# A change to a kernel

A Trainium2 kernel in raw Bass. Each change is traced through the code before it is run; then its result is given, and at the end why.

## The inputs

The reference program's inputs, by name, type and shape:

~~~text
x: float32 [4, 64, 256, 256]
L0_conv_kw1: float32 [1, 1, 8, 8, 2]
L0_conv_kw2: float32 [1, 1, 8, 8, 2]
L0_conv_qw1: float32 [1, 1, 8, 8, 2]
L0_conv_qw2: float32 [1, 1, 8, 8, 2]
L0_conv_vw1: float32 [1, 1, 8, 8, 2]
L0_conv_vw2: float32 [1, 1, 8, 8, 2]
L0_conv_mix_w1: float32 [1, 1, 32, 32, 2]
L0_conv_mix_w2: float32 [1, 1, 32, 32, 2]
L0_conv_mix_bias: float32 [1]
L0_conv_mix_skip_w: float32 [1, 1]
L0_conv_mix_skip_b: float32 [1]
L0_conv_mix_norm_w: float32 [1]
L0_conv_mix_norm_b: float32 [1]
L0_conv_norm1_w: float32 [1]
L0_conv_norm1_b: float32 [1]
L0_conv_an_w: float32 [1]
L0_conv_an_b: float32 [1]
L0_conv_norm2_w: float32 [1]
L0_conv_norm2_b: float32 [1]
L0_conv_mon_w: float32 [1]
L0_conv_mon_b: float32 [1]
~~~

## The kernel

This version passes the check below. Parts that the changes do not touch are left out, as marked.

~~~python
import numpy as np
from contextlib import ExitStack
import concourse.bass as bass
from concourse import mybir
B, IMGS, H, W = 4, 64, 256, 256
GROUPS, GW = 32, 8
HC = WC = 2
NU, NV = 64, 32
LU, LV = 17, 8
LOW = LU * LV
# ... lines 11 to 19 stand in the diff
SC_N1W, SC_N1B, SC_AW, SC_N2W, SC_K, SC_MW, SC_OW, SC_AB, SC_OB = range(SCALARS)
U_ORDER = np.concatenate([np.arange(-8, 9), np.arange(9, 32), np.arange(-32, -8)])
def place(image):
    return 4 * (image // 4) + 2 * (image % 2) + image // 2 % 2
def tables():
# ... lines 25 to 39 left out
    inv_h = np.tile(np.stack([np.cos(ang(u, h)), -np.sin(ang(u, h))], 1), (2, 1, 1))
    v, w = np.arange(NV), np.arange(W)
    both = np.where(v == 0, 1, 2)[:, None]
    inv_w = np.tile(np.concatenate([both * np.cos(ang(v, w)), -both * np.sin(ang(v, w))]), (2, 1))
    stand = np.arange(IMGS)
# ... lines 45 to 57 stand in the diff
    AX = mybir.AxisListType
    MUL, ADD, SUB = ALU.mult, ALU.add, ALU.subtract
    ctx = ExitStack()
    with ctx:
        def sb(name, shape, dt=F32):
            return ctx.enter_context(nc.sbuf_tensor(name, shape, dt))
        def sem(name):
            return ctx.enter_context(nc.semaphore(name))
        X = sb("X", [128, IMGS, HC, W])
# ... lines 67 to 73 stand in the diff
        INVH = sb("INVH", [128, 2, H])
        INVW = sb("INVW", [128, W])
        GROUP = sb("GROUP", [128, 16])
# ... lines 77 to 84 stand in the diff
        LW = sb("LW", [IMGS, 3, 2, LOW])
        LM = sb("LM", [IMGS, 2, LOW])
        OLOW = sb("OLOW", [IMGS, LOW])
        MIXR = sb("MIXR", [128, NV])
# ... lines 89 to 95 stand in the diff
        ALPHA = sb("ALPHA", [128, 2, 8, GROUPS])
# ... lines 97 to 102 stand in the diff
        sqf = SQ[0:IMGS, :, :].rearrange("p a n -> p (a n)")
        low3 = lambda ap, r: ap.rearrange("p (r n) -> p r n", r=r)
        QKV = sqf[:, 0:6 * LOW].rearrange("p (n r k) -> p n r k", n=3, r=2)
        TMP = sqf[:, 6 * LOW:10 * LOW].rearrange("p (n r k) -> p n r k", n=2, r=2)
        XL = low3(sqf[:, 10 * LOW:12 * LOW], 2)
        AT = low3(sqf[:, 12 * LOW:15 * LOW], 3)
# ... lines 109 to 122 stand in the diff
            return ctx.enter_context(nc.psum_tensor(name, [128, 512], F32))
        psY = [bank(f"psY{i}") for i in range(2)]
        psT = [bank(f"psT{i}") for i in range(2)]
# ... lines 126 to 132 stand in the diff
        tables_in = sem("tables_in")
        setup_vec = sem("setup_vec")
        setup_done = sem("setup_done")
        y_made = sem("y_made")
        y_kept = sem("y_kept")
        squared = sem("squared")
        q_summed = sem("q_summed")
# ... lines 140 to 146 stand in the diff
        scaled_w = sem("scaled_w")
        z_made = sem("z_made")
# ... lines 149 to 164 left out
        energy_part = sem("energy_part")
        products = sem("products")
        turned = sem("turned")
        energy_sum = sem("energy_sum")
        var_made = sem("var_made")
        root_made = sem("root_made")
        coef_made = sem("coef_made")
        coef_spread = sem("coef_spread")
        scl_kept = sem("scl_kept")
        c2_kept = sem("c2_kept")
        d_made = sem("d_made")
        d_turned = sem("d_turned")
        d_added = sem("d_added")
        s_ready = sem("s_ready")
# ... lines 179 to 184 left out
        def over(ap, dims):
            return bass.AP(ap.tensor, ap.offset, [list(ap.ap[0])] + dims)
# ... lines 187 to 190 left out
        def _(sp):
            def load(nb, q):
                sp.dma_start(Xf[:, 2 * q:2 * (q + 1), :],
                             x_v[nb, :, 2 * q:2 * (q + 1), :]).then_inc(load_done[q], 16)
            def store(b, q):
                sp.wait_ge(out_made, 64 * b + 2 * (q + 1))
                sp.dma_start(out_v[b, :, 2 * q:2 * (q + 1), :],
# ... lines 198 to 204 stand in the diff
            sp.dma_start(FWD[:, :, :].rearrange("p a n -> p (a n)"), t_fwd).then_inc(fwd_in, 16)
            for q in range(PAIRS):
# ... lines 207 to 223 left out
        def _(pe):
            mm = nc.tensor.matmul
            def forward(nb, p):
                pe.wait_ge(load_done[p], 16 * nb + 16)
                if not (isinstance(nb, int) and nb == 0 and p < 2):
                    pe.wait_ge(y_kept, 32 * nb + p - 1)
                for i in range(2):
                    for c in range(WC):
                        for a in range(HC):
                            last = mm(psY[p % 2][:, (2 * i + c) * 128:(2 * i + c + 1) * 128],
# ... lines 234 to 246 stand in the diff
                    pe.wait_ge(products, 8 * b + g - 2)
                for jj in range(2):
                    col = 64 * (2 * (q % 2) + jj)
                    both = Y[:, :, :, 4 * q + 2 * jj:4 * q + 2 * jj + 2, :].rearrange("p c k h u -> p c k (h u)")
                    for c in range(WC):
                        for k in range(2):
                            last = mm(over(psM[g % 3][:, col:col + 1], [[256, 2], [1, 64]]), both[:, c, k, :],
                                      over(GWR[:, c, k, 0, 0:1], [[NV, 2], [1, 2 * NV]]),
                                      start=(c, k) == (0, 0), stop=(c, k) == (1, 1))
# ... lines 256 to 263 stand in the diff
                    for h in range(2):
                        rows = slice(64 * h, 64 * (h + 1))
                        last = mm(psT[h][:, 0:H],
                                  S[rows, q, part, :, :].rearrange("p j n -> p (j n)"),
                                  INVH[rows, part, :], start=part == 0, stop=part == 1)
                last.then_inc(t_made, 1)
# ... lines 270 to 276 stand in the diff
                    for i in range(2):
                        rows = slice(64 * i, 64 * (i + 1))
                        last = mm(psP[(2 * s + i) % 3][:, W * a:W * (a + 1)], T[rows, s % 4, 128 * a:128 * (a + 1)],
# ... lines 280 to 295 stand in the diff
                    for c in range(WC):
                        last = mm(psZ[0:IMGS, 16 * n:16 * (n + 1)], Y[:, c, k, :, U0 + m],
                                  GWR[:, c, 0, k:k + 2, 0:LV], start=c == 0, stop=c == WC - 1)
                last.then_inc(z_made, 1)
                modes(b, 0)
                modes(b, 1)
                wait_alone(qk_ready, b + 1)
                for n in range(8):
                    o, size = (72, 64) if n // 4 else (0, 72)
                    src = QKV[:, (n % 4) // 2, n % 2, o:o + size]
                    last = nc.tensor.transpose(psQ[0:size, 64 * n:64 * (n + 1)], src, EYE[:, :])
                last.then_inc(qk_turned, 1)
                modes(b, 2)
                wait_alone(qk_kept, 2 * b + 2)
                for n in range(4):
                    size, q, k = ((72, n, 2 + n), (64, 2 + n, 4 + n))[n // 2]
                    last = mm(psB[0:IMGS, 256:320], QT[0:size, q, :], QT[0:size, k, :], start=n == 0, stop=n == 3)
                last.then_inc(logits_made, 1)
                modes(b, 3)
                modes(b, 4)
                wait_alone(probs_made, b + 1)
                nc.tensor.transpose(psB[0:IMGS, 320:384], PR[:, 0, :], EYE[:, :]).then_inc(probs_turned, 1)
                modes(b, 5)
# ... lines 319 to 365 stand in the diff
            with pe.Fori(1, B - 1) as b:
                attend(b)
# ... lines 368 to 371 left out
        def _(act):
            def keep_y(nb, p):
                act.wait_ge(y_made, 32 * nb + p + 1)
                i0 = place(2 * p)
                nc.scalar.activation(Y[:, :, :, i0:i0 + 3:2, :].rearrange("p c k i u -> p i (c k) u"),
                                     psY[p % 2][:, :].rearrange("p (i n u) -> p i n u", i=2, u=NU), ACT.Copy)\
                    .then_inc(y_kept, 1)
            def square(nb, n):
                act.wait_ge(load_done[n // 2], 16 * nb + 16)
                if not (isinstance(nb, int) and nb == 0 and n < RING):
                    act.wait_ge(q_summed, 64 * nb + n - RING + 1)
# ... lines 383 to 391 stand in the diff
                return nc.scalar.activation(S[:, q0:q1, 1, :, NV:NV + v1], S[:, q0:q1, 0, :, 0:v1], ACT.Copy, scale=-1.0)
            def turn_group(b, g):
# ... lines 394 to 406 stand in the diff
                act.wait_ge(ivar_made, 3 * b + 1)
                nc.scalar.activation(IM[:, 5:6], IM[:, 4:5], ACT.Sqrt).then_inc(iroot_made, 1)
                mode_powers(b, 0)
                act.wait_ge(qk_turned, b + 1)
                for n in range(2):
                    size = (72, 64)[n]
                    nc.scalar.activation(QT[0:size, 4 * n:4 * n + 4, :].rearrange("p n i -> p (n i)"),
                                         psQ[0:size, 256 * n:256 * (n + 1)], ACT.Copy).then_inc(qk_kept, 1)
                act.wait_ge(max_made, b + 1)
                nc.scalar.activation(PR[:, 0, :], psB[0:IMGS, 256:320], ACT.Exp, bias=IM[:, 8:9],
                                     scale=LOGIT_SCALE, accum_out=IM[:, 9:10]).then_inc(exp_made, 1)
                mode_powers(b, 1)
                act.wait_ge(probs_turned, b + 1)
                nc.scalar.activation(PR[:, 1, :], psB[0:IMGS, 320:384], ACT.Copy).then_inc(probs_kept, 1)
# ... lines 421 to 423 left out
                nc.scalar.activation(QKV[:, 0, :, :].rearrange("p r n -> p (r n)"), psA[0:IMGS, 0:2 * LOW], ACT.Square,
                                     accum_out=IM[:, 18:19])
                nc.scalar.activation(QKV[:, 1, 0, 0:2 * LU], psA[0:IMGS, 0:2 * LOW:LV], ACT.Square,
                                     accum_out=IM[:, 19:20]).then_inc(att_squared, 1)
                turn_group(b, 0)
                for m in range(2):
# ... lines 430 to 461 stand in the diff
                keep_y(0, p)
            attend(0)
# ... lines 464 to 469 left out
        @block.gpsimd
        def _(pool):
# ... lines 472 to 478 stand in the diff
                P.tensor_tensor(al, over(MR[:, 5, 0:1], [[0, 8], [1, GROUPS]]),
                                over(C2[:, 8 * g:8 * g + 1], [[1, 8], [0, GROUPS]]), MUL).then_inc(alpha_made, 1)
                pool.wait_ge(alpha_made, 16 * b + 2 * g + 1)
                P.tensor_tensor(al, al, over(ONES[:, 0:1], [[0, 8], [0, GROUPS]]), ADD).then_inc(alpha_made, 1)
                pool.wait_ge(alpha_made, 16 * b + 2 * g + 2)
            def scale_x(b, i):
                v = X[:, i, :, :].rearrange("p a (g j) -> p a g j", j=GW)
# ... lines 486 to 499 stand in the diff
                batch(b)
            batch(B - 1)
# ... lines 502 to 508 stand in the diff
                dve.wait_ge(link, Chain.base + Chain.n)
            def do(ins):
                ins.then_inc(link, 1)
                Chain.n += 1
            def step(ins):
                do(ins)
                wait_link()
            def tt(out, a, b, op):
                return V.tensor_tensor(out, a, b, op)
            def ts(out, a, s1, s2, op0, op1=None):
                return V.tensor_scalar(out, a, s1, s2, op0) if op1 is None else \
                    V.tensor_scalar(out, a, s1, s2, op0, op1)
            def stt(out, a, s, b, op0, op1):
                return V.scalar_tensor_tensor(out=out, in0=a, scalar=s, in1=b, op0=op0, op1=op1)
# ... lines 523 to 526 left out
            def setup(ins):
                ins.then_inc(setup_vec, 1)
                n_setup[0] += 1
# ... lines 530 to 535 stand in the diff
                setup(tt(KK[:, 0:1], KK[:, 0:1], SC[:, SC_N2W:SC_N2W + 1], MUL))
                setup(tt(KK[:, 1:2], k, k, MUL))
                setup(tt(KK[:, 2:3], KK[:, 0:1], k, MUL))
                setup(tt(KK[:, 3:4], mw, mw, MUL))
                setup(ts(KK[:, 3:4], KK[:, 3:4], EPS, None, ADD))
# ... lines 541 to 563 left out
            def low_tables():
                re, im_ = LM[:, 0, :], LM[:, 1, :]
                w2, w3 = tf[:, 0:LOW], tf[:, LOW:2 * LOW]
                col = lambda ap: ap.rearrange("p (u v) -> p u v", v=LV)[:, :, 0]
# ... lines 568 to 583 left out
                for r, op in enumerate((ADD, SUB)):
                    for n in (1, 2):
# ... lines 586 to 589 left out
                        setup(ts(col(w), w3[:, 0:LU], 0.5, None, MUL))
                setup(V.memset(LW[:, 2, :, 8 * LV:8 * LV + 1], 0.0))
# ... lines 592 to 602 stand in the diff
                s = S[:, 2 * g:2 * g + 2, 0, :, :].rearrange("p q j (r v) -> p q (j r) v", r=2)
                nat, rot = (psM[g % 3][:, 256 * t:256 * (t + 1)].rearrange("p (q n v) -> p q n v", q=2, v=NV)
                            for t in range(2))
                weights = lambda t: over(t[:, 0:1], [[0, 2], [0, 4], [1, NV]])
                do(tt(s, nat, weights(MIXR), MUL))
                do(tt(rot, rot, weights(MIXI), MUL))
                wait_link()
# ... lines 610 to 624 stand in the diff
                dve.wait_ge(groot_made, b + 1)
                step(V.reciprocal(r, rt))
                step(tt(OWN.rearrange("p (n c g) -> p n c g", n=2, c=WC),
                        over(MR[:, 0, 0:1], [[5 * GROUPS, 2], [16, WC], [1, 16]]),
                        over(GROUP[:, 0:1], [[0, 2], [0, WC], [1, 16]]), MUL))
                step(V.tensor_reduce(MW[:, 0:2, :].rearrange("p n c -> p (n c)"),
                                     OWN.rearrange("p (n g) -> p n g", g=16), AX.X, ADD))
                do(ts(MW[:, 2, :], MW[:, 0, :], float(H), None, MUL))
# ... lines 633 to 640 stand in the diff
                mr, rr = MR[0:IMGS, 0, 0:32], MR[0:IMGS, 5, 0:32]
                step(ts(t[0], mr, float(H * GW), None, MUL))
# ... lines 643 to 654 left out
                ts(im(4), im(2), 0.0, EPS, ALU.max, ADD).then_inc(ivar_made, 1)
# ... lines 656 to 706 left out
                ts(im(4), im(11), EPS, None, ADD).then_inc(ivar_made, 1)
# ... lines 708 to 711 left out
                step(V.reciprocal(im(13), im(5)))
                step(tt(im(13), im(13), sc(SC_AW), MUL))
                step(stt(im(14), im(11), im(13), im(15), MUL, ADD))
# ... lines 715 to 723 stand in the diff
                step(tt(TMP[:, 0, :, :], TMP[:, 0, :, :], over(OLOW[:, 0:1], [[0, 2], [1, LOW]]), MUL))
                do(V.tensor_reduce(im(30), cov, AX.X, ADD))
                do(ts(im(17), im(17), kk(1), None, MUL))
# ... lines 727 to 731 left out
                do(ts(im(23), im(16), kk(2), None, MUL))
                step(ts(im(24), im(16), sc(SC_N2W), None, MUL))
                step(tt(im(24), im(24), im(24), MUL))
                do(ts(im(24), im(24), kk(3), None, MUL))
# ... lines 736 to 757 stand in the diff
                do(ts(RC[:, 0:32], PAIR[:, :], im(31), im(16), MUL, MUL))
                wait_link()
                do(ts(im(34), im(32), im(29), im(22), MUL, MUL))
                do(ts(RC[:, 32:64], PAIR[:, :], im(33), None, MUL))
# ... lines 762 to 793 stand in the diff
                    dve.wait_ge(tables_in, 16 * TABLES)
                if p in setups:
                    setups[p]()
                sum_squares(0, p)
# ... lines 798 to 807 left out
def kernel(x, L0_conv_kw1, L0_conv_kw2, L0_conv_qw1, L0_conv_qw2, L0_conv_vw1, L0_conv_vw2, L0_conv_mix_w1,
# ... lines 809 to 813 left out
    def low(w1, w2):
        w1, w2 = np.asarray(w1)[0, 0], np.asarray(w2)[0, 0]
        rows = np.concatenate([w2, w1, np.zeros((1,) + w1.shape[1:], w1.dtype)])
        return rows.transpose(2, 0, 1).reshape(-1)
    low_w = np.concatenate([low(L0_conv_qw1, L0_conv_qw2), low(L0_conv_kw1, L0_conv_kw2),
# ... lines 819 to 843 left out
~~~

## The check

Each version is built for the chip and then run in the instruction-level simulator with its race detector on. The run must end, and the outputs must be finite and agree with the reference within bounds. A version can fail by a data race, a semaphore race, a deadlock, NaN or inf, wrong values, a read of memory that it has not written, or a refusal by the build. The simulator fills memory that was never written with NaN and refuses most reads of bytes that still belong to an earlier tile.

## Change 1, to the kernel above

~~~diff
--- before.py
+++ after.py
@@ -11,9 +11,12 @@
 U0 = 8
 PAIRS, QUADS, NG = IMGS // 2, IMGS // 4, IMGS // 8
 TABLES = 15
-LAG = 5
+LAG = 3
 RING = 4
-FIRST = 2
+QRING = 8
+SPLIT = 5
+WARM = 5
+PIECES = ((0, 2), (2, 2 * SPLIT), (2 * SPLIT, QUADS))
 EPS = 1e-5
 LOGIT_SCALE = float(64 * 64) * 64.0
 SCALARS = 9
@@ -45,13 +48,14 @@
     group_of = (p[:, None] // GW == np.arange(16)[None, :])
     side = (stand[:, None] // 2 % 2 == p[None, :] // 64)
     pair = (2 * (stand[:, None] // 4) + stand[:, None] % 2 == np.arange(PAIRS)[None, :])
-    rows = np.stack([p % 64 != NV, p % 64 == 0, -1.0 * (p % 64 == NV), p % 64 != U0, p < 64, p >= 64], 1)
+    rows = np.stack([p % 64 != NV, p % 64 == 0, -1.0 * (p % 64 == NV), p % 64 != U0, p < 64, p >= 64]
+                    + [p // 32 == i for i in range(4)], 1)
     f = lambda t: np.ascontiguousarray(t.reshape(t.shape[0], -1).astype(np.float32))
     return {"t_fwd": f(fwd), "t_w": f(gw), "t_inv_h": f(inv_h), "t_inv_w": f(inv_w),
             "t_group": f(group_of), "t_eye": f(np.eye(IMGS)), "t_side": f(side), "t_pair": f(pair),
-            "t_rows": f(rows), "t_pick": f(np.tile(np.arange(2 * IMGS - 1) == IMGS - 1, (128, 1)))}
+            "t_rows": f(rows), "t_sel": f(p[:, None] % GROUPS == np.arange(GROUPS)[None, :])}
 def spectral_block(nc, x, mix_re, mix_im, mix_mirror, low_w, low_mix, scalars,
-                   t_fwd, t_w, t_inv_h, t_inv_w, t_group, t_eye, t_side, t_pair, t_rows, t_pick, out):
+                   t_fwd, t_w, t_inv_h, t_inv_w, t_group, t_eye, t_side, t_pair, t_rows, t_sel, out):
     F32 = mybir.dt.float32
     ALU = mybir.AluOpType
     ACT = mybir.ActivationFunctionType
@@ -67,7 +71,7 @@
         Y = sb("Y", [128, WC, 2, IMGS, NU])
         SQ = sb("SQ", [128, RING, HC * W])
         T = sb("T", [128, 4, W])
-        QP = sb("QP", [128, RING, GROUPS])
+        QP = sb("QP", [128, QRING, GROUPS])
         FWD = sb("FWD", [128, HC, 128])
         GWT = sb("GWT", [128, WC, 2, 3, NV])
         GWR = sb("GWR", [128, WC, 2, 3, NV])
@@ -77,8 +81,8 @@
         EYE = sb("EYE", [IMGS, IMGS])
         SIDE = sb("SIDE", [IMGS, 128])
         PAIR = sb("PAIR", [IMGS, PAIRS])
-        ROWS = sb("ROWS", [128, 6])
-        PICK = sb("PICK", [128, 2 * IMGS - 1])
+        ROWS = sb("ROWS", [128, 10])
+        SEL = sb("SEL", [128, GROUPS])
         ONES = sb("ONES", [128, 128])
         SC = sb("SC", [128, SCALARS])
         KK = sb("KK", [128, 6])
@@ -89,7 +93,6 @@
         MIXI = sb("MIXI", [128, NV])
         OMEGA = sb("OMEGA", [128, NV])
         FP = sb("FP", [128, 32])
-        FPH = sb("FPH", [128, 32, 2])
         SCL = sb("SCL", [128, PAIRS])
         BIA = sb("BIA", [128, PAIRS])
         C2 = sb("C2", [128, IMGS])
@@ -97,6 +100,7 @@
         STA = sb("STA", [IMGS, 64])
         MR = sb("MR", [128, 6, GROUPS])
         MW = sb("MW", [128, 3, WC])
+        SUMS = sb("SUMS", [128, 3])
         IM = sb("IM", [IMGS, 36])
         Xf = X[:, :, :, :].rearrange("p i a w -> p i (a w)")
         S = Y[:, 0, 0, :, :].rearrange("p (q t j) n -> p q t j n", t=2, j=2)
@@ -109,14 +113,16 @@
         tf = T[0:IMGS, :, :].rearrange("p a n -> p (a n)")
         PR = tf[:, 0:2 * IMGS].rearrange("p (n i) -> p n i", n=2)
         XL2 = tf[:, 128:128 + 2 * LOW]
-        A = low3(tf[:, 400:400 + 2 * LOW], 2)
-        DM = low3(tf[:, 672:672 + 2 * LOW], 2)
         EARLY = tf[:, 400:528]
-        OWN = T[:, :, :].rearrange("p a n -> p (a n)")[:, 672:736]
-        RC = tf[:, 0:96]
-        E2 = tf[:, 128:192]
+        OWN, TOT, PAD = (T[:, 2, :][:, 160 + 32 * 0:224], T[:, 3, 0:64], T[:, 3, 64:128])
+        late = Y[0:IMGS, 1, :, 16:24, :].rearrange("p k i u -> p k (i u)")
+        A, MA = low3(late[:, 0, 0:2 * LOW], 2), low3(late[:, 1, 0:2 * LOW], 2)
+        D = late[:, :, 2 * LOW:3 * LOW]
+        spare = Y[:, 0, 1, 20:24, :].rearrange("p i u -> p (i u)")
+        RC, E2 = spare[0:IMGS, 0:96], spare[0:IMGS, 96:160]
+        FPH = spare[:, 160:224]
         af = ALPHA[:, :, :, :].rearrange("p s i g -> p (s i g)")
-        POW = af.rearrange("p (s j n) -> p s j n", s=2, j=4)
+        pow_of = lambda g: Y[:, 0, 1, 8 * g:8 * g + 4, :]
         MRE, MIM, MMIR = af[:, 0:NV], af[:, NV:2 * NV], af[:, 2 * NV:2 * NV + 2]
         QT = Y[:, 1, 1, 0:8, :]
         def bank(name):
@@ -126,7 +132,8 @@
         psP = [bank(f"psP{i}") for i in range(3)]
         psB = bank("psB")
         psM = [psY[0], psY[1], psP[2]]
-        psZ, psA, psQ, psD = psT[0], psT[1], psP[0], psP[2]
+        psZ, psA, psQ = psT[0], psT[1], psP[0]
+        psE = [psT[1], psB]
         load_done = [sem(f"load_done{q}") for q in range(PAIRS)]
         store_done = [sem(f"store_done{q}") for q in range(PAIRS)]
         fwd_in = sem("fwd_in")
@@ -140,7 +147,8 @@
         q_added = sem("q_added")
         link = sem("link")
         sums_made = sem("sums_made")
-        sums_kept = sem("sums_kept")
+        totals_in = sem("totals_in")
+        pad_made = sem("pad_made")
         totals_made = sem("totals_made")
         gvar_made = sem("gvar_made")
         groot_made = sem("groot_made")
@@ -198,7 +206,7 @@
                              Xf[:, 2 * q:2 * (q + 1), :]).then_inc(store_done[q], 16)
             flat = lambda t: t.rearrange("p r n -> p (r n)")
             small = [(GWT[:, :, :, :, :].rearrange("p a b n v -> p (a b n v)"), t_w), (flat(INVH[:, :, :]), t_inv_h),
-                     (INVW[:, :], t_inv_w), (GROUP[:, :], t_group), (EYE[:, :], t_eye), (PICK[:, :], t_pick),
+                     (INVW[:, :], t_inv_w), (GROUP[:, :], t_group), (EYE[:, :], t_eye), (SEL[:, :], t_sel),
                      (SIDE[:, :], t_side), (PAIR[:, :], t_pair), (ROWS[:, :], t_rows), (SC[:, :], scalars),
                      (MRE, mix_re), (MIM, mix_im), (MMIR, mix_mirror), (flat(LM[:, :, :]), low_mix),
                      (LW[:, :, :, :].rearrange("p n r k -> p (n r k)"), low_w)]
@@ -234,13 +242,10 @@
                                       X[:, 2 * p + i, a, c * 128:(c + 1) * 128], FWD[:, a, :],
                                       start=a == 0, stop=a == HC - 1)
                 last.then_inc(y_made, 1)
-            def add_squares(nb, p):
-                pe.wait_ge(q_summed, 64 * nb + 2 * p + 2)
-                for i in range(2):
-                    n = place(2 * p + i)
-                    last = mm(psB[0:IMGS, 32:64], PICK[:, IMGS - 1 - n:2 * IMGS - 1 - n], QP[:, (2 * p + i) % RING, :],
-                              start=p + i == 0, stop=2 * p + i == IMGS - 1)
-                last.then_inc(q_added, 1)
+            def add_squares(nb, k):
+                pe.wait_ge(q_summed, 64 * nb + 4 * k + 4)
+                quad = QP[:, 4 * (k % 2):4 * (k % 2) + 4, :].rearrange("p i g -> p (i g)")
+                mm(psB[:, 480 + k:481 + k], quad, ONES[:, 0:1], start=True, stop=True).then_inc(q_added, 1)
             def modes(b, q):
                 g = q // 2
                 if q % 2 == 0 and g >= 3:
@@ -256,8 +261,9 @@
                 if q % 2:
                     last.then_inc(modes_made, 1)
             def inverse_h(b, q):
-                if q in (0, FIRST):
-                    pe.wait_ge(s_ready, 2 * b + 1 + (q > 0))
+                for n, (q0, q1) in enumerate(PIECES):
+                    if q == q0:
+                        pe.wait_ge(s_ready, 3 * b + n + 1)
                 if q:
                     pe.wait_ge(t_kept, 32 * b + 2 * q)
                 for part in range(2):
@@ -270,7 +276,7 @@
             def inverse_w(b, s):
                 pe.wait_ge(t_kept, 32 * b + s + 1)
                 if s == 1:
-                    pe.wait_ge(d_added, 4 * b + 4)
+                    pe.wait_ge(products, 8 * b + 6)
                 if s:
                     pe.wait_ge(out_made, 64 * b + 2 * s - 1)
                 for a in range(HC):
@@ -280,16 +286,37 @@
                                   INVW[rows, :], start=True, stop=True)
                         if a == HC - 1:
                             last.then_inc(synth_made, 1)
-            def wait_alone(semaphore, count):
+            def wait_alone(semaphore, count, ps=psA):
                 pe.wait_ge(semaphore, count)
-                mm(psA[:, 0:1], ONES[0:64, :], ONES[0:64, 0:1], start=True, stop=True)
+                mm(ps[:, 0:1], ONES[0:64, :], ONES[0:64, 0:1], start=True, stop=True)
+            def energy(b, part):
+                pe.wait_ge(energy_part, 10 * b + (6, 10)[part])
+                mm(psE[part][0:IMGS, 496:497], FPH, ONES[:, 0:1],
+                   start=True, stop=True).then_inc(energy_sum, 1)
+            def spread(b, part):
+                pe.wait_ge(coef_made, 2 * b + part + 1)
+                mm(psE[part][:, 320:416], SIDE[:, :], RC, start=True, stop=True)
+                mm(psE[part][:, 416:480], ONES[0:IMGS, :], E2, start=True, stop=True).then_inc(coef_spread, 1)
+            def turn_low(b, part):
+                j0, j1 = (0, 4 * SPLIT) if part == 0 else (4 * SPLIT, 32)
+                wait_alone(d_made, 2 * b + part + 1, psB)
+                for r in range(2):
+                    for v in range(LV):
+                        vals = D[:, r, :].rearrange("p (u v) -> p u v", v=LV)[:, :, v]
+                        col = LV * r + v
+                        for h in range(2):
+                            last = mm(psB[64 * h:64 * h + LU, col:16 * (j1 - j0):16], vals, EYE[:, 2 * j0 + h:2 * j1:2],
+                                      start=True, stop=True)
+                last.then_inc(d_turned, 1)
             def attend(b):
-                pe.wait_ge(y_kept, 32 * b + 32)
+                pe.wait_ge(totals_in, b + 1)
+                mm(psZ[:, 288:352], ONES[:, :], TOT, start=True, stop=True).then_inc(totals_made, 1)
                 for c in range(WC):
-                    last = mm(psB[0:IMGS, 16 * c:16 * (c + 1)], Y[:, c, 0, :, U0], GROUP[:, :], start=True, stop=True)
-                last.then_inc(sums_made, 1)
-                pe.wait_ge(sums_kept, b + 1)
-                mm(psB[:, 64:128], ONES[0:IMGS, :], STA[:, :], start=True, stop=True).then_inc(totals_made, 1)
+                    mm(psQ[0:IMGS, 16 * c:16 * (c + 1)], Y[:, c, 0, :, U0], GROUP[:, :], start=True, stop=True)
+                pe.wait_ge(pad_made, b + 1)
+                mm(psQ[0:IMGS, 32:64], PAD, SEL[:, :], start=True, stop=True).then_inc(sums_made, 1)
+                for n in range(WARM):
+                    mm(psA[:, 0:256], ONES[:, :], FWD[:, :, :].rearrange("p a n -> p (a n)"), start=True, stop=True)
                 pe.wait_ge(scaled_w, 4 * b + 4)
                 for n in range(LU):
                     k, m = (0, n) if n < 9 else (1, n - 8)
@@ -319,47 +346,55 @@
                 wait_alone(probs_kept, b + 1)
                 mm(psA[0:IMGS, 0:2 * LOW], PR[:, 1, :], QKV[:, 2, :, :].rearrange("p r n -> p (r n)"),
                    start=True, stop=True).then_inc(att_made, 1)
-                for q in range(6, QUADS):
+                for q in range(6, 2 * SPLIT + 1):
                     modes(b, q)
-                pe.wait_ge(energy_part, 9 * b + 9)
-                mm(psB[0:IMGS, 448:449], FPH[:, :, :].rearrange("p j h -> p (j h)"), ONES[:, 0:1],
-                   start=True, stop=True).then_inc(energy_sum, 1)
-                pe.wait_ge(coef_made, b + 1)
-                mm(psB[:, 128:224], SIDE[:, :], RC, start=True, stop=True)
-                mm(psB[:, 384:448], ONES[0:IMGS, :], E2, start=True, stop=True).then_inc(coef_spread, 1)
-                wait_alone(d_made, b + 1)
-                for r in range(2):
-                    for v in range(LV):
-                        vals = DM[:, r, :].rearrange("p (u v) -> p u v", v=LV)[:, :, v]
-                        for h in range(2):
-                            last = mm(psD[64 * h:64 * h + LU, LV * r + v::2 * LV], vals, EYE[:, h::2],
-                                      start=True, stop=True)
-                last.then_inc(d_turned, 1)
+                energy(b, 0)
+                modes(b, 2 * SPLIT + 1)
+                spread(b, 0)
+                turn_low(b, 0)
+                modes(b, 2 * SPLIT + 2)
                 inverse_h(b, 0)
+                modes(b, 2 * SPLIT + 3)
             def produce(b, more):
-                for s in range(PAIRS + (LAG if more else 0)):
-                    if s % 2 and s + 1 < PAIRS:
-                        inverse_h(b, (s + 1) // 2)
-                    if more and s >= LAG:
-                        if s == LAG:
+                for u in range(QUADS + (LAG if more else 0)):
+                    new = more and u >= LAG
+                    if new:
+                        if u == LAG:
                             pe.wait_ge(products, 8 * b + 8)
-                        forward(b + 1, s - LAG)
-                    if s < PAIRS:
-                        inverse_w(b, s)
-                    if more and s >= LAG + 2:
-                        add_squares(b + 1, s - LAG - 2)
+                        forward(b + 1, 2 * (u - LAG))
+                        forward(b + 1, 2 * (u - LAG) + 1)
+                    if u == LAG:
+                        energy(b, 1)
+                    if u == LAG + 1:
+                        pe.wait_ge(var_made, 2 * b + 2)
+                    if u == LAG + 2:
+                        spread(b, 1)
+                    if u == LAG + 3:
+                        pe.wait_ge(c2_kept, 2 * b + 2)
+                        turn_low(b, 1)
+                    if u == LAG + 4:
+                        pe.wait_ge(d_added, 6 * b + 6)
+                    if new and u > LAG:
+                        add_squares(b + 1, u - LAG - 1)
+                    if u < QUADS:
+                        inverse_w(b, 2 * u)
+                        if u + 1 < QUADS:
+                            inverse_h(b, u + 1)
+                        inverse_w(b, 2 * u + 1)
+                    if u < 2:
+                        modes(b, 2 * SPLIT + 4 + u)
                 if more:
-                    add_squares(b + 1, PAIRS - 2)
-                    add_squares(b + 1, PAIRS - 1)
+                    add_squares(b + 1, QUADS - 1)
             pe.wait_ge(fwd_in, 16)
-            for p in range(PAIRS):
-                forward(0, p)
-                if p == 3:
+            for k in range(QUADS):
+                forward(0, 2 * k)
+                forward(0, 2 * k + 1)
+                if k == 2:
                     pe.wait_ge(tables_in, 16 * TABLES)
-                if p >= 3:
-                    add_squares(0, p - 3)
-            for p in range(PAIRS - 3, PAIRS):
-                add_squares(0, p)
+                if k >= 2:
+                    add_squares(0, k - 2)
+            for k in range(QUADS - 2, QUADS):
+                add_squares(0, k)
             pe.wait_ge(setup_done, 1)
             attend(0)
             produce(0, True)
@@ -383,9 +418,7 @@
                 nc.scalar.activation(SQ[:, n % RING, :], Xf[:, n, :], ACT.Square).then_inc(squared, 1)
             def mode_powers(b, g):
                 act.wait_ge(modes_made, 8 * b + g + 1)
-                if g >= 2:
-                    act.wait_ge(energy_part, 9 * b + g - 1)
-                nc.scalar.activation(POW[:, g % 2, :, :], psM[g % 3][:, 0:256].rearrange("p (j n) -> p j n", j=4),
+                nc.scalar.activation(pow_of(g), psM[g % 3][:, 0:256].rearrange("p (j n) -> p j n", j=4),
                                      ACT.Square).then_inc(powers, 1)
             def turn(q0, q1, v1):
                 nc.scalar.activation(S[:, q0:q1, 1, :, 0:v1], S[:, q0:q1, 0, :, NV:NV + v1], ACT.Copy)
@@ -394,13 +427,19 @@
                 act.wait_ge(products, 8 * b + g + 1)
                 turn(2 * g, 2 * g + 2, NV).then_inc(turned, 1)
             def keep_t(b, p):
-                if p == 0:
-                    act.wait_ge(scl_kept, 2 * b + 2)
+                if p in (0, 4 * SPLIT):
+                    act.wait_ge(scl_kept, 4 * b + (2 if p == 0 else 4))
                 act.wait_ge(t_made, 16 * b + p // 2 + 1)
                 if p >= 4:
                     act.wait_ge(synth_made, 64 * b + 2 * p - 6)
                 nc.scalar.activation(T[:, p % 4, :], psT[p % 2][:, 0:H], ACT.Identity,
                                      bias=BIA[:, p:p + 1], scale=SCL[:, p:p + 1]).then_inc(t_kept, 1)
+            def root(b, part):
+                act.wait_ge(var_made, 2 * b + part + 1)
+                nc.scalar.activation(IM[:, 29:30], IM[:, 28:29], ACT.Sqrt).then_inc(root_made, 1)
+            def low_piece(b, n):
+                act.wait_ge(d_added, 6 * b + 2 * n + 2)
+                turn(*PIECES[n], LV).then_inc(s_ready, 1)
             def attend(b):
                 act.wait_ge(gvar_made, b + 1)
                 nc.scalar.activation(MR[:, 4, :], MR[:, 3, :], ACT.Sqrt).then_inc(groot_made, 1)
@@ -430,32 +469,38 @@
                     act.wait_ge(ivar_made, 3 * b + 2 + m)
                     nc.scalar.activation(IM[:, 5 + 17 * m:6 + 17 * m], IM[:, 4:5], ACT.Sqrt).then_inc(iroot_made, 1)
                 turn_group(b, 1)
-                for g in range(3, NG):
+                for g in range(3, SPLIT):
                     mode_powers(b, g)
                     turn_group(b, g - 1)
-                turn_group(b, NG - 1)
-                act.wait_ge(var_made, b + 1)
-                nc.scalar.activation(IM[:, 29:30], IM[:, 28:29], ACT.Sqrt).then_inc(root_made, 1)
-                for n, (q0, q1) in enumerate(((0, FIRST), (FIRST, QUADS))):
-                    act.wait_ge(d_added, 4 * b + 2 * n + 2)
-                    turn(q0, q1, LV).then_inc(s_ready, 1)
-                    if n == 0:
-                        keep_t(b, 0)
-                        keep_t(b, 1)
+                turn_group(b, SPLIT - 1)
+                root(b, 0)
+                mode_powers(b, SPLIT)
+                low_piece(b, 0)
+                keep_t(b, 0)
+                keep_t(b, 1)
+                low_piece(b, 1)
+                turn_group(b, SPLIT)
+                mode_powers(b, SPLIT + 1)
             def produce(b, more):
-                for s in range(PAIRS + (LAG if more else 0)):
-                    new = more and s >= LAG
-                    turn = s % 2 and s + 1 < PAIRS
+                for u in range(QUADS + (LAG if more else 0)):
+                    new = more and u >= LAG
+                    if 0 < u < QUADS:
+                        keep_t(b, 2 * u)
+                        keep_t(b, 2 * u + 1)
+                    if u == 1:
+                        turn_group(b, SPLIT + 1)
+                    if u == 2:
+                        mode_powers(b, SPLIT + 2)
+                        turn_group(b, SPLIT + 2)
+                    if u == LAG + 1:
+                        root(b, 1)
+                    if u == LAG + 4:
+                        low_piece(b, 2)
                     if new:
-                        square(b + 1, 2 * (s - LAG))
-                    if turn:
-                        keep_t(b, s + 1)
-                    if new:
-                        square(b + 1, 2 * (s - LAG) + 1)
-                    if turn:
-                        keep_t(b, s + 2)
-                    if new:
-                        keep_y(b + 1, s - LAG)
+                        for p in (2 * (u - LAG), 2 * (u - LAG) + 1):
+                            square(b + 1, 2 * p)
+                            square(b + 1, 2 * p + 1)
+                            keep_y(b + 1, p)
             for p in range(PAIRS):
                 square(0, 2 * p)
                 square(0, 2 * p + 1)
@@ -472,7 +517,7 @@
             P = nc.gpsimd
             def weigh(b, g):
                 pool.wait_ge(powers, 8 * b + g + 1)
-                v = POW[:, g % 2, :, :].rearrange("p j (r v) -> p j r v", r=2)
+                v = pow_of(g).rearrange("p j (r v) -> p j r v", r=2)
                 P.tensor_tensor(v, v, over(OMEGA[:, 0:1], [[0, 4], [0, 2], [1, NV]]), MUL).then_inc(powers_weighted, 1)
             def alphas(b, g):
                 al = ALPHA[:, g % 2, :, :]
@@ -486,14 +531,18 @@
                 al = over(ALPHA[:, i // 8 % 2, place(i) % 8, 0:1], [[0, HC], [1, GROUPS], [0, GW]])
                 P.tensor_tensor(v, v, al, MUL).then_inc(x_scaled, 1)
             def batch(b):
+                for g in range(SPLIT + 1):
+                    weigh(b, g)
+                late = {2: SPLIT + 1, 12: SPLIT + 2}
                 for g in range(NG):
-                    weigh(b, g)
-                pool.wait_ge(c2_kept, b + 1)
-                for g in range(NG):
+                    if g in (0, SPLIT):
+                        pool.wait_ge(c2_kept, 2 * b + 1 + (g > 0))
                     if g >= 2:
                         pool.wait_ge(x_scaled, 64 * b + 8 * g - 8)
                     alphas(b, g)
                     for i in range(8 * g, 8 * g + 8):
+                        if i in late:
+                            weigh(b, late[i])
                         scale_x(b, i)
             batch(0)
             with pool.Fori(1, B - 1) as b:
@@ -502,7 +551,7 @@
         @block.vector
         def _(dve):
             V = nc.vector
-            LINKS = 93
+            LINKS = 108
             class Chain:
                 base, n = 0, 0
             def wait_link():
@@ -530,6 +579,7 @@
                 dve.wait_ge(setup_vec, n_setup[0])
             setup(V.memset(ONES[:, :], 1.0))
             setup(V.memset(IM[:, :], 0.0))
+            setup(V.memset(FP[:, :], 0.0))
             def scalar_tables():
                 k, mw = SC[:, SC_K:SC_K + 1], SC[:, SC_MW:SC_MW + 1]
                 setup(tt(KK[:, 0:1], mw, SC[:, SC_OW:SC_OW + 1], MUL))
@@ -592,11 +642,13 @@
                 V.memset(IM[:, 0:1], 0.0).then_inc(setup_done, 1)
                 dve.wait_ge(setup_done, 1)
             def sum_squares(nb, p):
-                if not (isinstance(nb, int) and nb == 0 and p < RING // 2):
-                    dve.wait_ge(q_added, 32 * nb + p - RING // 2 + 1)
+                k = p // 2
+                if p % 2 == 0 and not (isinstance(nb, int) and nb == 0 and k < 2):
+                    dve.wait_ge(q_added, 16 * nb + k - 1)
                 for n in (2 * p, 2 * p + 1):
                     dve.wait_ge(squared, 64 * nb + n + 1)
-                    V.tensor_reduce(QP[:, n % RING, :], SQ[:, n % RING, :].rearrange("p (a g j) -> p g a j", a=HC, j=GW),
+                    V.tensor_reduce(QP[:, 4 * (k % 2) + place(n) % 4, :],
+                                    SQ[:, n % RING, :].rearrange("p (a g j) -> p g a j", a=HC, j=GW),
                                     AX.XY, ADD).then_inc(q_summed, 1)
             def mix_products(b, g):
                 dve.wait_ge(powers, 8 * b + g + 1)
@@ -610,15 +662,21 @@
                 tt(s, s, rot, ADD).then_inc(products, 1)
             def fold_powers(b, g):
                 dve.wait_ge(powers_weighted, 8 * b + g + 1)
-                V.tensor_reduce(FP[:, 4 * g:4 * g + 4], POW[:, g % 2, :, :], AX.X, ADD).then_inc(energy_part, 1)
+                V.tensor_reduce(FP[:, 4 * g:4 * g + 4], pow_of(g), AX.X, ADD).then_inc(energy_part, 1)
             def attend(b):
-                dve.wait_ge(sums_made, b + 1)
-                dve.wait_ge(q_added, 32 * b + 32)
-                V.tensor_copy(STA[:, :], psB[0:IMGS, 0:64]).then_inc(sums_kept, 1)
+                dve.wait_ge(y_kept, 32 * b + 32)
+                step(V.tensor_reduce(SUMS[:, 0:2], Y[:, :, 0, :, U0], AX.X, ADD))
+                for c in range(WC):
+                    do(ts(TOT[:, 16 * c:16 * (c + 1)], GROUP[:, :], SUMS[:, c:c + 1], None, MUL))
+                dve.wait_ge(q_added, 16 * b + 16)
+                step(V.tensor_reduce(SUMS[:, 2:3], psB[:, 480:496], AX.X, ADD))
+                ts(TOT[:, 32:64], SEL[:, :], SUMS[:, 2:3], None, MUL).then_inc(totals_in, 1)
+                tt(PAD.rearrange("p (k i) -> p k i", i=4), over(psB[:, 480:481], [[1, 16], [0, 4]]),
+                   over(ROWS[:, 6:7], [[0, 16], [1, 4]]), MUL).then_inc(pad_made, 1)
                 dve.wait_ge(totals_made, b + 1)
                 n_g = 1.0 / (IMGS * H * GW)
                 m, q, v, ve, rt, r = (MR[:, n, :] for n in (0, 1, 2, 3, 4, 5))
-                step(ts(MR[:, 0:2, :].rearrange("p n g -> p (n g)"), psB[:, 64:128], n_g, None, MUL))
+                step(ts(MR[:, 0:2, :].rearrange("p n g -> p (n g)"), psZ[:, 288:352], n_g, None, MUL))
                 step(tt(v, m, m, MUL))
                 step(tt(v, q, v, SUB))
                 ts(ve, v, 0.0, EPS, ALU.max, ADD).then_inc(gvar_made, 1)
@@ -633,8 +691,10 @@
                 for c in range(WC):
                     ts(GWR[:, c, :, :, :], GWT[:, c, :, :, :], MW[:, 1, c:c + 1], None, MUL).then_inc(scaled_w, 1)
                 wait_link()
+                dve.wait_ge(sums_made, b + 1)
                 for c in range(WC):
                     ts(Y[:, c, 0, :, U0], Y[:, c, 0, :, U0], MW[:, 2, c:c + 1], None, SUB).then_inc(scaled_w, 1)
+                do(V.tensor_copy(STA[:, :], psQ[0:IMGS, 0:64]))
                 step(tt(q, r, m, MUL))
                 ST, Q = STA[:, 0:32], STA[:, 32:64]
                 t = [EARLY[:, 32 * n:32 * (n + 1)] for n in range(4)]
@@ -715,9 +775,6 @@
                 step(stt(im(14), im(14), im(13), im(2), MUL, ADD))
                 ts(im(4), im(14), 0.0, EPS, ALU.max, ADD).then_inc(ivar_made, 1)
                 do(ts(im(17), im(14), 0.0, None, ALU.max))
-                a_flat = A.rearrange("p r n -> p (r n)")
-                x_flat = XL.rearrange("p r n -> p (r n)")
-                d_flat = DM.rearrange("p r n -> p (r n)")
                 step(ts(a_flat, att, im(13), None, MUL))
                 step(tt(cov, a_flat, x_flat, ADD))
                 step(tt(cov, cov, cov, MUL))
@@ -736,22 +793,35 @@
                 do(stt(im(25), im(23), -1.0, im(0), MUL, MUL))
                 d2 = TMP[:, 1, :, :]
                 low_w = lambda r: over(LM[:, r, 0:1], [[0, 2], [1, LOW]])
-                do(tt(DM, A, low_w(0), MUL))
+                do(tt(MA, A, low_w(0), MUL))
                 do(tt(d2, A[:, ::-1, :], low_w(1), MUL))
                 wait_link()
                 for r, op in enumerate((SUB, ADD)):
-                    do(tt(DM[:, r, :], DM[:, r, :], d2[:, r, :], op))
-                for g in range(3, NG):
+                    do(tt(MA[:, r, :], MA[:, r, :], d2[:, r, :], op))
+                wait_link()
+                for g in range(3, SPLIT):
                     mix_products(b, g)
                     fold_powers(b, g)
-                dve.wait_ge(energy_part, 9 * b + 8)
-                tt(FPH[:, :, :], over(FP[:, 0:1], [[1, 32], [0, 2]]), over(ROWS[:, 4:5], [[0, 32], [1, 2]]), MUL)\
+                halve_energies(b, 0)
+                deviations(b, 0)
+                coefficients(b, 0)
+                keep_spread(b, 0)
+                mix_products(b, SPLIT)
+                add_low(b, 0)
+                add_low(b, 1)
+                fold_powers(b, SPLIT)
+            a_flat = A.rearrange("p r n -> p (r n)")
+            x_flat = XL.rearrange("p r n -> p (r n)")
+            def halve_energies(b, part):
+                dve.wait_ge(energy_part, 10 * b + (5, 9)[part])
+                tt(FPH.rearrange("p (j h) -> p j h", h=2), over(FP[:, 0:1], [[1, 32], [0, 2]]), over(ROWS[:, 4:5], [[0, 32], [1, 2]]), MUL)\
                     .then_inc(energy_part, 1)
-                wait_link()
-                dve.wait_ge(energy_sum, b + 1)
-                step(ts(im(28), psB[0:IMGS, 448:449], im(30), 0.0, ADD, ALU.max))
+            def deviations(b, part):
+                dve.wait_ge(energy_sum, 2 * b + part + 1)
+                step(ts(im(28), psE[part][0:IMGS, 496:497], im(30), 0.0, ADD, ALU.max))
                 ts(im(28), im(28), im(24), EPS * EPS, MUL, ADD).then_inc(var_made, 1)
-                dve.wait_ge(root_made, b + 1)
+            def coefficients(b, part):
+                dve.wait_ge(root_made, 2 * b + part + 1)
                 step(V.reciprocal(im(31), im(29)))
                 do(ts(im(32), im(31), im(23), 1.0, MUL, ADD))
                 do(ts(im(33), im(31), im(25), kk(5), MUL, ADD))
@@ -762,32 +832,54 @@
                 do(ts(RC[:, 64:96], PAIR[:, :], im(32), None, MUL))
                 step(ts(E2, EYE[:, :], im(32), None, MUL))
                 V.memset(im(35), 0.0).then_inc(coef_made, 1)
-                stt(d_flat, a_flat, im(34), d_flat, MUL, ADD).then_inc(d_made, 1)
-                dve.wait_ge(coef_spread, b + 1)
-                do(ts(BIA[:, :], psB[:, 160:192], ROWS[:, 1:2], None, MUL))
-                ts(SCL[:, :], psB[:, 128:160], ROWS[:, 0:1], None, MUL).then_inc(scl_kept, 1)
-                wait_link()
-                stt(BIA[:, :], psB[:, 192:224], ROWS[:, 2:3], BIA[:, :], MUL, ADD).then_inc(scl_kept, 1)
-                V.tensor_copy(C2[:, :], psB[:, 384:448]).then_inc(c2_kept, 1)
-                dve.wait_ge(d_turned, b + 1)
-                for q0, q1 in ((0, FIRST), (FIRST, QUADS)):
-                    for h in range(2):
-                        rows = slice(64 * h, 64 * h + LU)
-                        s = S[rows, q0:q1, 0, :, :].rearrange("p q j (r v) -> p q (j r) v", r=2)[:, :, :, 0:LV]
-                        d = psD[rows, 32 * q0:32 * q1].rearrange("p (q n v) -> p q n v", n=4, v=LV)
-                        tt(s, s, d, ADD).then_inc(d_added, 1)
+                stt(D, A, im(34), MA, MUL, ADD).then_inc(d_made, 1)
+            def keep_spread(b, part):
+                p0, p1 = ((0, 4 * SPLIT), (4 * SPLIT, PAIRS))[part]
+                ps = psE[part]
+                dve.wait_ge(coef_spread, 2 * b + part + 1)
+                do(ts(BIA[:, p0:p1], ps[:, 352 + p0:352 + p1], ROWS[:, 1:2], None, MUL))
+                ts(SCL[:, p0:p1], ps[:, 320 + p0:320 + p1], ROWS[:, 0:1], None, MUL).then_inc(scl_kept, 1)
+                wait_link()
+                stt(BIA[:, p0:p1], ps[:, 384 + p0:384 + p1], ROWS[:, 2:3], BIA[:, p0:p1], MUL, ADD).then_inc(scl_kept, 1)
+                V.tensor_copy(C2[:, 2 * p0:2 * p1], ps[:, 416 + 2 * p0:416 + 2 * p1]).then_inc(c2_kept, 1)
+            def add_low(b, n):
+                q0, q1 = PIECES[n]
+                base = 0 if n < 2 else q0
+                dve.wait_ge(d_turned, 2 * b + 1 + (n > 1))
+                for h in range(2):
+                    rows = slice(64 * h, 64 * h + LU)
+                    s = S[rows, q0:q1, 0, :, :].rearrange("p q j (r v) -> p q (j r) v", r=2)[:, :, :, 0:LV]
+                    d = psB[rows, 32 * (q0 - base):32 * (q1 - base)].rearrange("p (q n v) -> p q n v", n=4, v=LV)
+                    tt(s, s, d, ADD).then_inc(d_added, 1)
             def finish(b, n):
                 dve.wait_ge(x_scaled, 64 * b + n + 1)
                 dve.wait_ge(synth_made, 64 * b + n + 1)
                 v = Xf[:, n, :]
                 tt(v, v, psP[n % 3][:, :], ADD).then_inc(out_made, 1)
             def produce(b, more):
-                for s in range(PAIRS + (LAG if more else 0)):
-                    if more and s >= LAG:
-                        sum_squares(b + 1, s - LAG)
-                    if s < PAIRS:
-                        finish(b, 2 * s)
-                        finish(b, 2 * s + 1)
+                for u in range(QUADS + (LAG if more else 0)):
+                    if u == 0:
+                        mix_products(b, SPLIT + 1)
+                        fold_powers(b, SPLIT + 1)
+                    if u == 2:
+                        mix_products(b, SPLIT + 2)
+                    if u == LAG:
+                        fold_powers(b, SPLIT + 2)
+                        halve_energies(b, 1)
+                    if u == LAG + 1:
+                        deviations(b, 1)
+                    if u == LAG + 3:
+                        keep_spread(b, 1)
+                    if u == LAG + 4:
+                        add_low(b, 2)
+                    if more and u >= LAG:
+                        sum_squares(b + 1, 2 * (u - LAG))
+                        sum_squares(b + 1, 2 * (u - LAG) + 1)
+                    if u == LAG + 1:
+                        coefficients(b, 1)
+                    if u < QUADS:
+                        for n in range(4 * u, 4 * u + 4):
+                            finish(b, n)
             setups = {6: scalar_tables, 8: mixer_tables, 11: low_tables}
             for p in range(PAIRS):
                 if p == 5:
~~~

### Trace

1. Hunks in order.
- Constants: LAG 5→3 (now counted in quads), QRING=8, SPLIT=5, WARM=5, PIECES=(0,2),(2,10),(10,16).
- Tables: ROWS has 10 columns, SEL replaces PICK.
- Buffers: QP has 8 slots, SUMS is new. OWN/TOT/PAD lie in T slots 2 and 3. A/MA/D lie in Y[0:64,1,:,16:24,:]. RC/E2/FPH lie in Y[:,0,1,20:24,:]. POW becomes pow_of(g)=Y[:,0,1,8g:8g+4,:].
- PSUM: psD goes, psE=[psT[1], psB].
- Semaphores: totals_in and pad_made added, sums_kept removed.
- PE: squares by quad into psB 480:496, new energy/spread/turn_low, attend and produce rewritten.
- ACT: mode_powers, keep_t, root, low_piece, produce.
- Pool: weigh split over two phases.
- DVE: LINKS 108, FP memset, totals, two-part coefficients, produce.

2. Square sums. `QP[:, 4 * (k % 2) + place(n) % 4, :]` fills a half; `add_squares` uses 128 columns (i g), so psB[p,480+k] belongs to stand 4k+p//32, group p%32. PAD multiplies by ROWS 6..9 and SEL folds p%32, giving output row 4k+i. Correct layout. Slot reuse: k=2 waits q_added 16nb+1, which is add 0; k=0 of a later batch waits 16nb-1, the previous batch's k=14. Both halves close.

3. Totals. SUMS 0:2 follow y_kept 32b+32. `step(...SUMS[:, 2:3]...)` waits for all links, so both TOT halves written by `do` have landed before the final ts raises totals_in. PE no longer waits y_kept itself, but totals_in comes from DVE after that wait. T slot 3 was last read by inverse_w(31) and DVE's finish(63) waited for synth_made. psQ is psP[0], last read by finish(63), 63%3=0, also before totals_in. DVE subtracts the mean from Y only after sums_made; the mms reading Y are earlier. psZ 288:352 clears z's 272 columns, and PE starts z only at scaled_w 4b+4, past DVE's read of psZ.

4. Does STA arrive in time? `do(V.tensor_copy(STA...))` is followed by `step(tt(q, r, m, MUL))`, whose wait covers it. PE's next write of psQ is behind qk_ready.

5. Link count. New per batch: SUMS 2, TOT 2, STA 1 = 5; a second deviations adds 1; a second coefficients adds recip, 32, 33, RC, 34, RC, RC, E2 = 8; a second keep_spread adds 1. Sum 15, and 93+15=108. Where Chain is reset stands in left-out lines; with all links still inside one batch, the constant fits.

6. Y overlays. pow_of(2) is rows 16:20 and the spare is 20:24, disjoint. RC 0:96, E2 96:160, FPH 160:224 are disjoint. A and MA take 0:272 of the two k planes, D 272:408. QT rows 0:8 are elsewhere. Is group 2 still needed by modes when A is written? PE issues modes(b,5) before the att matmul, and the Trainium skill's TensorE page says matmuls complete in program order, so att_made covers it. pow_of(g) is written after modes_made for g.

7. Survival into batch b+1. keep_y p=8..11 overwrite rows 16:24. forward(b+1,8) is issued at u=LAG+4=7. energy(b,1) is at u=3, spread(b,1) at 5, turn_low(b,1) at 6, all earlier on PE; y_made therefore carries the order. Rows 0:4 fall at forward(b+1,0), after products 8b+8, later than fold 0 on DVE. The SQ overlays TMP and XL are reused by square(b+1), but coefficients(b,1) reads only A, MA and IM; MA was finished in attend.

8. Energy counts. Folds 0..4 give 5, halve gives 6; folds 5,6,7 give 9, halve 10. These match (5,9) and (6,10). The first part reads FP columns 20:32 unwritten in batch 0: closed by `setup(V.memset(FP[:, :], 0.0))`. Those rows (stands 40..63) are not used by part 0: SCL 0:20, C2 0:40 and EYE columns below 40.

9. turn_low shapes. Part 0: `col:16*20:16` is 20 columns against EYE h:40:2, 20. Part 1: 12 against 40+h:64:2, 12. add_low reads psB 0:64, 64:320, then 0:192. d_added is 6 a batch, waits 6b+2, +4, +6; d_turned 2b+1 and 2b+2; scl_kept 4b+2 and 4b+4; s_ready 3b+1..3. All agree.

10. psB conflicts, since add_squares shares the bank with part 1. u=3: energy writes col 496; DVE reads it in deviations at u=4, and PE waits var_made 2b+2 before add_squares(b+1,0). u=5: spread, then add_squares 1 immediately. Could it meet keep_spread's read? DVE gets there only after finish at u=5, whose synth_made comes from inverse_w(11), issued after add_squares 1. u=6: PE waits c2_kept 2b+2 before turn_low; add_squares 2 precedes inverse_w(13), for which DVE's finish(27) waits before add_low at u=7. u=7: PE waits d_added 6b+6 before add_squares 3. No overlap in any slot.

11. psT[1] and psP. inverse_h(b,0) writes the bank of spread part 0, psT[1]: it waits s_ready 3b+1, behind add_low(0), behind keep_spread(0). energy(b,0) follows all reads of att through energy_part 6. psM[2]=psP[2] for g=5: inverse_w(1) waits products 8b+6, and mix 5 itself waits powers. Group 6 on psY[0] waits products 8b+4, group 7 8b+5; forward waits 8b+8.

12. Same-engine order: add_low reads S that mix_products wrote. The Trainium skill's VectorE page warns that DRAIN does not secure this. For groups 0..4, ACT's turn_group(4) waits products 8b+5, then root_made releases DVE. For 5..7, turn_group(7) at u=2 precedes ACT's squares, which DVE waits on (finish waits in the last batch reach it through keep_t).

13. Deadlock, b to b+1. u=0: DVE mix 6 needs powers 7, from ACT's end of attend, from modes(13), PE's end of attend. fold 6 needs Pool's weigh 6 before i=2; Pool has c2_kept 2b+1 already. finish(2),(3) need x_scaled 3,4, after that weigh. u=1: PE inverse_w(2) needs out_made 3. u=2: ACT mode_powers 7 needs modes(15) at PE u=1; finish(11) needs x_scaled 12, before weigh 7 at i=12. u=3: fold 7 then runs; energy(b,1) gets 10. u=4: forward(2,3) need y_kept from ACT u=3; var, root and coefficients run in line. u=5 coef_made ready; u=6 c2; u=7 d_added. Pool group 5 needs c2_kept 2b+2 from u=6; finish(40) is u=10. u=9 inverse_h(10) needs s_ready 3b+3 from ACT u=7. The last batch's 16 trips reach u=7. No cycle.

14. Space: PICK loses 380 bytes, FPH 256; QP gains 512, ROWS 16, SUMS 12. It shrinks. New Vector operands have at most one PSUM tensor, and Pool touches only SBUF.

15. Weighing: no printed line leads to a fault. The riskiest access is add_squares(b+1, ·) in psB beside DVE's reads of the same bank, closed by `pe.wait_ge(var_made, 2 * b + 2)`, `pe.wait_ge(c2_kept, 2 * b + 2)` and `pe.wait_ge(d_added, 6 * b + 6)` together with finish's synth_made wait. What remains open is only the unseen Chain reset. The version is expected to pass.

Verdict before the run: it passes the check (chance of passing: 84 in 100).

### Result

The version passed the check. It also gave the right result on a Trainium2 chip.

## Why change 1 passed

A near version read memory that it had not written, or went out of bounds:

~~~text
RuntimeError: Attempt to read data for sbuf tensor FP (id: 31) accessed memory that's partially uninitialized
~~~

From that version to this one:

~~~diff
--- before.py
+++ after.py
@@ -580,4 +580,5 @@
             setup(V.memset(ONES[:, :], 1.0))
             setup(V.memset(IM[:, :], 0.0))
+            setup(V.memset(FP[:, :], 0.0))
             def scalar_tables():
                 k, mw = SC[:, SC_K:SC_K + 1], SC[:, SC_MW:SC_MW + 1]
~~~

With `SPLIT = 5`, attention runs `fold_powers` for groups 0 to 4 and then `halve_energies(b, 0)`. The folds write `FP[:, 4 * g:4 * g + 4]`, so columns 0:20. The halving reads all 32 columns through `over(FP[:, 0:1], [[1, 32], [0, 2]])`. In batch 0, groups 5 to 7, columns 20:32, have not been folded yet. The added `setup(V.memset(FP[:, :], 0.0))` writes them first. The near version differs only by that line, and its message names `FP` as "partially uninitialized". The first part's read of `FP` is the printed read that fits. That an unwritten read fails is the check's rule; the columns come from the code.

A finite filler is also enough for the values. `FP` columns 20:32 give energy rows 40 to 63. Those rows enter the 64-row contractions of `spread` and `turn_low`, but `PAIR` and `EYE` give them weight zero in the columns kept: `SCL` and `BIA` 0:20, `C2` 0:40, and standing columns below 40. Zero times a finite number is harmless, while a NaN would spread. In later batches these columns hold the previous batch's finite energies. The second part halves after groups 5 to 7 are folded and recomputes the coefficients. How leftover bytes would act on a chip without the memset is not run.

The trace in hindsight. The forecast was right. Step 8 decided it: columns 20:32 unwritten in batch 0, closed by the memset. Two side statements are false. Step 8: "not used by part 0"; stands 40..63 do enter the 64-row contractions, with weight zero in the kept columns, so they must be finite. Step 7: "reads only A, MA and IM"; `coefficients` also reads `PAIR`, `EYE` and `kk(5)`, none of them in the `SQ` overlays, so its conclusion stands. The recount in step 5 holds: 5 + 1 + 8 + 1 = 15, and 93 + 15 = 108. Its open doubt, the `Chain` reset in left-out lines, is settled for the checked run by the pass.

To carry over. When a reduction is split so that its first part runs before all slots are filled, compare the columns written by then with the full width read, in the first batch. Check too that the filler is finite wherever zero weights are meant to remove it.
